# A change to a kernel

A Trainium2 kernel in raw Bass. Each change is traced through the code before it is run; then its result is given, and at the end why.

## The inputs

From the reference program:

~~~python
kernel_name = 'mk_seq_postln_d1_jaxref_r4_43dfb8'
~~~

The reference program's inputs, by name, type and shape:

~~~text
L0_attn_x: float32 [8, 1024, 256]
L0_attn_Wq: float32 [256, 1024]
L0_attn_bq: float32 [1024]
L0_attn_Wk: float32 [256, 1024]
L0_attn_bk: float32 [1024]
L0_attn_Wv: float32 [256, 1024]
L0_attn_bv: float32 [1024]
L0_attn_Wo: float32 [1024, 256]
L0_attn_bo: float32 [256]
L0_ffn_in_proj_w: float32 [768, 256]
L0_ffn_in_proj_b: float32 [768]
L0_ffn_out_proj_w: float32 [256, 256]
L0_ffn_out_proj_b: float32 [256]
L0_ffn_ln1_g: float32 [256]
L0_ffn_ln1_b: float32 [256]
L0_ffn_ln2_g: float32 [256]
L0_ffn_ln2_b: float32 [256]
L0_ffn_wg: float32 [256, 8]
L0_ffn_w1: float32 [8, 256, 1024]
L0_ffn_b1: float32 [8, 1024]
L0_ffn_w2: float32 [8, 1024, 256]
L0_ffn_b2: float32 [8, 256]
~~~

## The kernel

This version passes the check below. Parts that the changes do not touch are left out, as marked.

~~~python
from contextlib import ExitStack
import concourse.bass as bass
from concourse import mybir
F32 = mybir.dt.float32
BF16 = mybir.dt.bfloat16
ALU = mybir.AluOpType
ACT = mybir.ActivationFunctionType
AX = mybir.AxisListType
P = 128
B, S, D = 8, 1024, 256
NB = P // B
T = S // NB
CH = D // P
H, C = 16, 64
HID = H * C
HH = H // 2
HC = HH * C
MH = 4
E, FF = 8, 1024
FC = FF // P
CAP = B * S // E
EPS = 1e-5
NEG = -1e30
SPLIT = 52
ROWS = C - SPLIT
GROUPS = [(0, 4), (44, 8)] + [g for j in range(4, 24, 4) for g in ((j, 4), (44 - j, 4))]
NG = len(GROUPS)
SLOTS, VSLOTS = 4, 4
RB = 4
NRB = ROWS // RB
assert NG % SLOTS == 0 and NG % VSLOTS == 0 and ROWS == NG and sum(nj for _, nj in GROUPS) == SPLIT
FT = 4
def size(g):
    j0, nj = GROUPS[g]
    return nj * HH * (SPLIT - j0)
def slot_size(i, slots):
    return max(size(g) for g in range(i, NG, slots))
def build(nc, x, Wq, bq, Wk, bk, Wv, bv, Wo, bo, in_w, in_b, out_w, out_b, g1, be1, g2, be2, wg, w1, b1, w2, b2, out):
    with ExitStack() as ctx:
        def sb(name, shape, dt=F32):
            return ctx.enter_context(nc.sbuf_tensor("sb_" + name, shape, dt))
        def ps(name):
            return ctx.enter_context(nc.psum_tensor("ps_" + name, [P, 512], F32))
        def sems(names):
            return [ctx.enter_context(nc.semaphore(n)) for n in names.split()]
        wqkv = sb("wqkv", [P, CH, 3, HID])
# ... lines 47 to 51 left out
        BO = 3 * HID
        BV, BOUT, BE = BO + D, BO + 2 * D, BO + 3 * D
        NBIAS = BE + E * D
# ... lines 55 to 63 left out
        before = sb("before", [P, P], BF16)
        gains = sb("gains", [P, 4, D])
        scan_max = sb("scan_max", [P, HC])
        scan_min = sb("scan_min", [P, HC])
        first_of = sb("first_of", [P, E])
        NJ = max(nj for _, nj in GROUPS)
        causal = sb("causal", [P, NJ, NJ])
        minus_half = sb("minus_half", [P, FT])
        minus_later = sb("minus_later", [3, 2])
        x_in = sb("x_in", [P, D])
        xT = sb("xT", [P, CH, P])
# ... lines 75 to 80 left out
        ARENA = sum(slot_size(i, SLOTS) for i in range(SLOTS)) + sum(slot_size(i, VSLOTS) for i in range(VSLOTS))
        arena = sb("arena", [P, max(ARENA, 5 * 2048)])
# ... lines 83 to 107 left out
        var = sb("var", [P, 1])
        rstd = sb("rstd", [P, 1])
        chosen = sb("chosen", [P, T, E], BF16)
        keep = sb("keep", [P, T])
        keep4 = [sb(f"keep4_{i}", [P, FT]) for i in range(2)]
        st4 = sb("st4", [P, FT, 6])
        mv4 = sb("mv4", [P, FT, 2])
        var4 = sb("var4", [P, FT])
        rstd4 = sb("rstd4", [P, FT])
        prob, pv, at = [], [], 0
        for i in range(SLOTS):
            prob.append(arena[:, at:at + slot_size(i, SLOTS)])
# ... lines 120 to 130 left out
        bqk_raw = wide[3][0:4, 0:P]
        b2_raw = wide[4][0:3, :]
        bias_raw = prow[:].rearrange("p r h c -> p (r h c)")[0:3, 0:NBIAS]
        last = [wqkv[:, i, :, :].rearrange("p a n -> p (a n)").rearrange("p (f c d) -> p f c d", f=FT, c=3)
                for i in range(2)]
        q_ps = [ps("q0"), ps("q1")]
        v_ps = [ps("v0"), ps("v1")]
        acc_d, acc_n = ps("acc_d"), ps("acc_n")
        post, pre = ps("post"), ps("pre")
        scratch = nc.dram_tensor("scratch", [T, P, 3, D], F32, kind="Internal").ap()
# ... lines 141 to 157 left out
            "pv2_ps rden2_done o2_done o2T_ps o2T_sb out_ps y1_norm y1_gain y1_done y1_stored y1T_ps y1T_sb "
            "gate_ps lmax_done shifted_done lsum_done first_done fmax_done chosen_done gate_done "
            "moe_ps z_added z_stored")
        (rank_ps, rank_seq, keep_done, tiles_loaded0, tiles_loaded1, fin_seq, fin_var, fin_rstd, fin_out,
         out_stored0, out_stored1) = sems(
            "rank_ps rank_seq keep_done tiles_loaded0 tiles_loaded1 fin_seq fin_var fin_rstd fin_out "
            "out_stored0 out_stored1")
        loaded_e = [loaded_e0, loaded_e1]
        tiles_loaded = [tiles_loaded0, tiles_loaded1]
        out_stored = [out_stored0, out_stored1]
        xt = x.rearrange("l (t n) d -> t l n d", n=NB)
        outt = out.rearrange("l (t n) d -> t l n d", n=NB)
        def tile_of(ap, i):
            if isinstance(i, int):
                return ap[i]
            sub = ap[bass.ds(i, 1)]
            return sub.rearrange("a p c d -> (a p) c d")
        def by_head(ap, w=C):
            return ap.rearrange("p (h c) -> p h c", c=w)
        def group(buf, g):
            j0, nj = GROUPS[g]
            return buf[:, 0:size(g)].rearrange("p (j h i) -> p j h i", j=nj, h=HH)
        def row(ap):
            return ap.rearrange("(a n) -> a n", a=1)
        PLAN = {
# ... lines 183 to 187 left out
            "dve": [{3: ["fin"], 5: ["r"], 6: ["x2"], 7: ["pre_k"], 8: ["pre_q", "qk"], 9: ["pre_m"], 10: ["sc"]},
                    {0: ["pT"], 1: ["pv2"], 3: ["fin", "r2"], 4: ["y1"], 6: ["gate", "pre_k"], 7: ["pre_q", "gate_"],
                     8: ["pre_m", "moe0"], 10: ["moe1"]}],
            "pool": [{5: ["r"]}, {3: ["r2"]}],
        }
        def stages(eng, half, k, old, post_tile, next_half):
            for name in PLAN[eng][half].get(k, []):
                if next_half if name.startswith("pre") else old if name in ("fin", "at") else post_tile:
                    yield name
        def all_periods(eng, period):
            period(0, 0, new=True, old=False, post_tile=False, next_half=True)
            period(0, 1, new=True, old=True, post_tile=False, next_half=True)
            with eng.Fori(1, T - 1) as t:
                period(t, 0, new=True, old=True, post_tile=True, next_half=True)
                period(t, 1, new=True, old=True, post_tile=True, next_half=True)
            period(T - 1, 0, new=True, old=True, post_tile=True, next_half=True)
            period(T - 1, 1, new=True, old=True, post_tile=True, next_half=False)
            period(T, 0, new=False, old=True, post_tile=True, next_half=False)
            period(T, 1, new=False, old=False, post_tile=True, next_half=False)
        def behind(t, half, k, lag):
            if k >= lag:
                return t, half, k - lag
            return (t, 0, k - lag + NG) if half else (t - 1, 1, k - lag + NG)
        def halves(t, half):
            return t * 2 + half
        def nth(t, half, g):
            return t * (2 * NG) + (half * NG + g + 1)
        def wait(eng, sem, value):
            if not isinstance(value, int) or value > 0:
                eng.wait_ge(sem, value)
        block = ctx.enter_context(nc.Block())
        @block.sync
        def _(sp):
            for i, w in enumerate((Wq, Wk, Wv)):
                sp.dma_start(wqkv[:, :, i, :], w.rearrange("(c p) n -> p c n", p=P)).then_inc(loaded_w, 16)
            sp.dma_start(x_in[:], xt[0]).then_inc(x_loaded, 16)
            sp.dma_start(in_w_raw, in_w.rearrange("(r p) d -> p r d", p=P)).then_inc(loaded_raw, 16)
# ... lines 225 to 239 left out
            with sp.Fori(1, E // 2) as pair:
                for i in range(2):
                    e = pair * 2 + i
                    sp.wait_ge(we_ps, pair * 2 + (i - 1))
                    sp.dma_start(w1s[i], tile_of(w1.rearrange("e (c p) f -> e p c f", p=P), e)).then_inc(loaded_e[i], 16)
                    sp.dma_start(w2s[i], tile_of(w2.rearrange("e (c p) d -> e p c d", p=P), e)).then_inc(loaded_e[i], 16)
            def period(t, half, new, old, post_tile, next_half):
                if half == 0 and new and next_half and not (isinstance(t, int) and t == T - 1):
                    sp.wait_ge(xT_ps, t + 1)
                    sp.dma_start(x_in[:], tile_of(xt, t + 1)).then_inc(x_loaded, 16)
                if not post_tile:
                    return
                if half == 0:
                    wait(sp, r_done, t * 2 - 2)
                    sp.dma_start(x_res[:], tile_of(xt, t - 1)).then_inc(res_loaded, 16)
                    sp.wait_ge(x2_done, t)
                    sp.dma_start(tile_of(scratch, t - 1)[:, 0, :], x2[:]).then_inc(x2_stored, 16)
                else:
                    sp.wait_ge(y1_done, t)
                    sp.dma_start(tile_of(scratch, t - 1)[:, 1, :], y1[:]).then_inc(y1_stored, 16)
                    sp.wait_ge(z_added, t * 8)
                    sp.dma_start(tile_of(scratch, t - 1)[:, 2, :], z[:]).then_inc(z_stored, 16)
            all_periods(sp, period)
            sp.wait_ge(x2_stored, 16 * T)
            sp.wait_ge(y1_stored, 16 * T)
            sp.wait_ge(z_stored, 16 * T)
            sp.wait_ge(rank_ps, 3)
            def load(i, b):
                sp.dma_start(last[i].rearrange("p f c d -> p f (c d)"),
                             scratch[bass.ds(b * FT, FT)].rearrange("t p c d -> p t (c d)")).then_inc(tiles_loaded[i], 16)
            def store(i, b):
                sp.wait_ge(fin_out, b + 1)
                for f in range(FT):
                    sp.dma_start(tile_of(outt, b * FT + f), last[i][:, f, 0, :]).then_inc(out_stored[i], 16)
            load(0, 0)
            load(1, 1)
            with sp.Fori(0, T // FT // 2 - 1) as pair:
                for i in range(2):
                    store(i, pair * 2 + i)
                    sp.wait_ge(out_stored[i], pair * (16 * FT) + 16 * FT)
                    load(i, pair * 2 + (i + 2))
            for i in range(2):
                store(i, T // FT - 2 + i)
            for i in range(2):
                sp.wait_ge(out_stored[i], 16 * FT * (T // FT // 2))
        @block.gpsimd
        def _(pool):
            done = [0]
            def link(ins):
                ins.then_inc(pool_seq, 1)
                done[0] += 1
                pool.wait_ge(pool_seq, done[0])
            link(nc.gpsimd.memset(ident[:], 1.0))
            link(nc.gpsimd.affine_select(out=ident[:], in_=ident[:], compare_op=ALU.is_equal, fill=0.0, base=0,
                                         pattern=[[-1, P]], channel_multiplier=1))
            link(nc.gpsimd.memset(same_n[:], NEG))
            for l in range(-(B - 1), B):
                link(nc.gpsimd.affine_select(out=same_n[:], in_=same_n[:], compare_op=ALU.not_equal, fill=0.0,
                                             base=l * NB, pattern=[[-1, P]], channel_multiplier=1))
            blocks = [m[:].rearrange("p (l n) -> p l n", n=NB) for m in (entry, before)]
            link(nc.gpsimd.memset(entry[:], 1.0))
            link(nc.gpsimd.affine_select(out=blocks[0], in_=blocks[0], compare_op=ALU.is_ge, fill=0.0, base=0,
                                         pattern=[[-NB, B], [0, NB]], channel_multiplier=1))
            link(nc.gpsimd.affine_select(out=blocks[0], in_=blocks[0], compare_op=ALU.is_ge, fill=0.0, base=NB - 1,
                                         pattern=[[NB, B], [0, NB]], channel_multiplier=-1))
            link(nc.gpsimd.affine_select(out=earlier[:], in_=entry[:], compare_op=ALU.is_ge, fill=0.0, base=-1,
                                         pattern=[[1, P]], channel_multiplier=-1))
            link(nc.gpsimd.memset(before[:], 1.0))
            link(nc.gpsimd.affine_select(out=blocks[1], in_=blocks[1], compare_op=ALU.is_ge, fill=0.0, base=-1,
                                         pattern=[[NB, B], [0, NB]], channel_multiplier=-1))
            link(nc.gpsimd.memset(minus_later[:], -1.0))
            for part in range(2):
                link(nc.gpsimd.affine_select(out=minus_later[:, part:part + 1], in_=minus_later[:, part:part + 1],
                                             compare_op=ALU.is_ge, fill=0.0, base=-1 - part, pattern=[[0, 1]],
                                             channel_multiplier=1))
            link(nc.gpsimd.memset(minus_half[:], -0.5))
            link(nc.gpsimd.memset(causal[:], 0.0))
            link(nc.gpsimd.affine_select(out=causal[:], in_=causal[:], compare_op=ALU.is_ge, fill=NEG, base=0,
                                         pattern=[[-1, NJ], [1, NJ]], channel_multiplier=0))
            nc.gpsimd.memset(ones3[:], 1.0).then_inc(consts_ready, 1)
            pool.wait_ge(bias_ready, 2)
            nc.gpsimd.memset(prow[:], 0.0).then_inc(rows_zero, 1)
            def period(t, half, new, old, post_tile, next_half):
                for k in range(NG):
                    if new:
                        n, (j0, nj) = nth(t, half, k), GROUPS[k]
                        p = group(prob[k % SLOTS], k)
                        if k == 0:
                            pool.wait_ge(m_ready, halves(t, half) + 1)
                        pool.wait_ge(b_done, n)
                        nc.gpsimd.tensor_tensor(
                            p, p, by_head(negm[half][:])[:, :, j0:SPLIT].unsqueeze(1).broadcast_to([P, nj, HH, SPLIT - j0]),
                            ALU.add).then_inc(a_added, 1)
                        pool.wait_ge(a_added, n)
                        corner = p[:, :, :, 0:nj]
                        nc.gpsimd.tensor_tensor(corner, corner, causal[:, 0:nj, 0:nj].unsqueeze(2).broadcast_to([P, nj, HH, nj]),
                                                ALU.add).then_inc(a_done, 1)
                    for name in stages("pool", half, k, old, post_tile, next_half):
                        if name in ("r", "r2"):
                            pool.wait_ge(var_ready, t * 2 - (1 if name == "r" else 0))
                            nc.gpsimd.tensor_tensor(rstd[:], var[:], minus_half[:, 0:1], ALU.pow).then_inc(rstd_ready, 1)
            all_periods(pool, period)
            with pool.Fori(0, T // FT) as b:
                for i in range(2):
                    pool.wait_ge(fin_var, b * 2 + (i + 1))
                    nc.gpsimd.tensor_tensor(rstd4[:], var4[:], minus_half[:], ALU.pow).then_inc(fin_rstd, 1)
        @block.tensor
        def _(pe):
            mm = nc.tensor.matmul
# ... lines 349 to 384 left out
            def bias(bank, at, n):
                mm(bank[:, 0:n], ones3[:], bias3[:, at:at + n], start=True, stop=False)
            def project(bank, half, which):
                bias(bank, which * HID + half * HC, HC)
                for c in range(CH):
                    ins = mm(bank[:], xT[:, c, :], wqkv[:, c, which, half * HC:(half + 1) * HC], start=False, stop=(c == CH - 1))
                return ins
            def prepare(name, t, half):
                tn, hn = (t, 1) if half == 0 else (t + 1, 0)
                n = halves(tn, hn)
                if name == "pre_x":
                    pe.wait_ge(x_loaded, tn * 16 + 16)
                    wait(pe, k_sb, n)
                    for c in range(CH):
                        ins = nc.tensor.transpose(pre[:, c * P:(c + 1) * P], x_in[:, c * P:(c + 1) * P], ident[:])
                    ins.then_inc(xT_ps, 1)
                if name == "pre_k":
                    if hn == 0:
                        pe.wait_ge(xT_sb, tn + 1)
                    else:
                        wait(pe, z_added, t * 8 - 8)
                        wait(pe, k_sb, n)
                    project(pre, hn, 1).then_inc(k_ps, 1)
                if name == "pre_q":
                    wait(pe, qrow_ready, n - 1)
                    wait(pe, b_done, nth(t, half, 0) - 1)
                    wait(pe, m_ready, n - 1)
                    project(q_ps[hn], hn, 0).then_inc(q_ready, 1)
                if name == "pre_v":
                    wait(pe, e_done, nth(t, half, 0) - 1)
                    wait(pe, rowe_done, n * NRB - NRB)
                    project(v_ps[hn], hn, 2).then_inc(v_ready, 1)
            def sums(t, half, g, acc, buf, ready, done):
                pe.wait_ge(ready, nth(t, half, g))
                nj, j0 = GROUPS[g][1], GROUPS[g][0]
                for j in range(nj):
                    ins = mm(by_head(acc[:])[:, :, j0:SPLIT], ident[:], group(buf, g)[:, j], start=(g == 0 and j == 0),
                             stop=(g == NG - 1 and j == nj - 1), skip_group_check=True)
                ins.then_inc(done, 1)
            def denominators(t, half, g):
                if g == 0:
                    wait(pe, recip_done, halves(t, half))
                sums(t, half, g, acc_d, prob[g % SLOTS], p_done, d_done)
            def numerators(t, half, g):
                if g == 0:
                    wait(pe, finish_done, halves(t, half))
                sums(t, half, g, acc_n, pv[g % VSLOTS], e_done, f_done)
            def transposes(bank, src, n, done):
                for c in range(n):
                    ins = nc.tensor.transpose(bank[:, c * P:(c + 1) * P], src(c), ident[:])
                ins.then_inc(done, 1)
# ... lines 436 to 519 left out
                prepare(name, -1, 1)
            def period(t, half, new, old, post_tile, next_half):
                for k in range(NG):
                    if new if k >= 3 else old:
                        denominators(*behind(t, half, k, 3))
                    for name in stages("pe", half, k, old, post_tile, next_half):
                        prepare(name, t, half)
                        work(name, t, half)
                    if new if k >= 4 else old:
                        numerators(*behind(t, half, k, 4))
            all_periods(pe, period)
            pe.wait_ge(chosen_done, T)
            pe.wait_ge(m_ready, 2 * T)
            pe.wait_ge(e_done, 2 * T * NG)
            for m, bank in zip((earlier, entry, before), (q_ps[0], q_ps[1], v_ps[0])):
                mm(bank[:], m[:], chosen[:].rearrange("p t e -> p (t e)"), start=True, stop=True).then_inc(rank_ps, 1)
        @block.scalar
        def _(act):
# ... lines 538 to 562 left out
            def copy_out(ps_sem, n, dst, src, done):
                act.wait_ge(ps_sem, n)
                nc.scalar.copy(dst, src).then_inc(done, 1)
            def prepare(name, t, half):
                tn, hn = (t, 1) if half == 0 else (t + 1, 0)
                n = halves(tn, hn)
                if name == "pre_x":
                    copy_out(xT_ps, tn + 1, xT[:].rearrange("p c n -> p (c n)"), pre[:, 0:D], xT_sb)
                if name == "pre_k":
                    act.wait_ge(k_ps, n + 1)
                    wait(act, b_done, nth(t, half, 0) - 1)
                    wait(act, kscan, n * 2 - 2)
                    nc.scalar.mul(k8[hn][:], pre[:], 0.125).then_inc(k_sb, 1)
            def work(name, t):
                if name == "exp2":
                    act.wait_ge(max_done, t)
                    for h in range(MH):
                        ins = go(sc[:, h, :], sc[:, h, :], ACT.Exp, bias=nmx[:, h:h + 1], accum_out=den2[:, h:h + 1])
                    ins.then_inc(exp2_done, 1)
                if name == "x2":
                    copy_out(x2T_ps, t, x2T[:].rearrange("p c n -> p (c n)"), post[:, 0:D], x2T_sb)
                if name == "v2":
                    copy_out(v2_ps, t, v2[:], post[:, 0:D], v2_sb)
                if name == "pT":
                    copy_out(pT_ps, t, pT[:].rearrange("p h n -> p (h n)"), post[:], pT_sb)
                if name == "o2T":
                    copy_out(o2T_ps, t, o2T[:].rearrange("p c n -> p (c n)"), post[:, 0:D], o2T_sb)
                if name == "y1T":
                    copy_out(y1T_ps, t, y1T[:].rearrange("p c n -> p (c n)"), post[:, 0:D], y1T_sb)
                if name == "gate":
                    act.wait_ge(shifted_done, t)
                    go(expd[:], shifted[:], ACT.Exp, accum_out=lsum[:]).then_inc(lsum_done, 1)
            prepare("pre_x", -1, 1)
            prepare("pre_k", -1, 1)
            act.wait_ge(rows_zero, 1)
            def period(t, half, new, old, post_tile, next_half):
                for k in range(NG):
                    if new if k >= 1 else old:
                        te, he, g = behind(t, half, k, 1)
                        act.wait_ge(a_done, nth(te, he, g))
                        p = prob[g % SLOTS]
                        go(p, p, ACT.Exp).then_inc(p_done, 1) if size(g) == p.shape[1] else \
                            go(p[:, 0:size(g)], p[:, 0:size(g)], ACT.Exp).then_inc(p_done, 1)
                    if new:
                        n, i = halves(t, half), SPLIT + k
                        if k == 0:
                            act.wait_ge(k_sb, n + 1)
                            act.wait_ge(qrow_ready, n + 1)
                            act.wait_ge(m_ready, n + 1)
                            wait(act, finish_done, n - 1)
                        if k % RB == 0:
                            wait(act, rowf_done, n * NRB - NRB + (k // RB + 1))
                        for h in range(HH):
                            ins = go(prow[:, k, h, 0:i + 1], k8[half][:, h * C:h * C + i + 1], ACT.Exp,
                                     bias=negm[half][:, h * C + i:h * C + i + 1], scale=qrow[half][:, h, k:k + 1],
                                     accum_out=drow[half][:, h, k:k + 1])
                        ins.then_inc(row_done, 1)
                    for name in stages("act", half, k, old, post_tile, next_half):
                        if name == "at":
                            c0 = 4 * (1 - half)
                            if half == 1:
                                wait(act, wo_ps, t)
                            copy_out(at_ps, halves(t, half), attnT[:, c0:c0 + 4, :].rearrange("p c n -> p (c n)"), post[:], at_sb)
                        prepare(name, t, half)
                        work(name, t)
            all_periods(act, period)
        @block.vector
        def _(dve):
            tt, stt, ts = nc.vector.tensor_tensor, nc.vector.scalar_tensor_tensor, nc.vector.tensor_scalar
            done = [0]
            def link(ins):
                ins.then_inc(dve_seq, 1)
                done[0] += 1
                dve.wait_ge(dve_seq, done[0])
# ... lines 637 to 666 left out
            def prepare(name, t, half):
                tn, hn = (t, 1) if half == 0 else (t + 1, 0)
                n = halves(tn, hn)
                if name == "pre_k":
                    dve.wait_ge(k_sb, n + 1)
                    nc.vector.tensor_tensor_scan(kmax[:], scan_max[:], k8[hn][:], 0.0, ALU.add, ALU.max).then_inc(kscan, 1)
                    nc.vector.tensor_tensor_scan(kmin[:], scan_min[:], k8[hn][:], 0.0, ALU.add, ALU.min).then_inc(kscan, 1)
                if name == "pre_q":
                    dve.wait_ge(q_ready, n + 1)
                    wait(dve, row_done, n * ROWS - ROWS)
                    nc.vector.tensor_copy(qrow[hn][:], by_head(q_ps[hn][:])[:, :, SPLIT:C]).then_inc(qrow_ready, 1)
                    dve.wait_ge(kscan, n * 2 + 2)
                    for buf in (kmax, kmin):
                        stt(out=buf[:], in0=q_ps[hn][:], scalar=-1.0, in1=buf[:], op0=ALU.mult, op1=ALU.mult).then_inc(mprod, 1)
                if name == "pre_m":
                    dve.wait_ge(mprod, n * 2 + 2)
                    wait(dve, a_added, nth(t, half, 0) - 1)
                    tt(negm[hn][:], kmax[:], kmin[:], ALU.min).then_inc(m_ready, 1)
# ... lines 685 to 696 left out
            def times_v(t, half, g):
                (j0, nj), n = GROUPS[g], nth(t, half, g)
                w = SPLIT - j0
                if g == 0:
                    dve.wait_ge(v_ready, halves(t, half) + 1)
                dve.wait_ge(p_done, n)
                wait(dve, f_done, n - VSLOTS)
                tt(group(pv[g % VSLOTS], g), group(prob[g % SLOTS], g),
                   by_head(v_ps[half][:])[:, :, j0:j0 + nj].rearrange("p h j -> p j h").unsqueeze(3).broadcast_to([P, nj, HH, w]),
                   ALU.mult).then_inc(e_done, 1)
            def rows_times_v(t, half, b):
                dve.wait_ge(v_ready, halves(t, half) + 1)
                dve.wait_ge(row_done, halves(t, half) * ROWS + (b + 1) * RB)
                p = prow[:, b * RB:(b + 1) * RB]
                tt(p, p, by_head(v_ps[half][:]).unsqueeze(1).broadcast_to([P, RB, HH, C]), ALU.mult).then_inc(rowe_done, 1)
            def rows_sum(t, half, b):
                dve.wait_ge(rowe_done, halves(t, half) * NRB + (b + 1))
                nc.vector.tensor_reduce(nrow[:, :, b * RB:(b + 1) * RB].rearrange("p h r -> p r h"),
                                        prow[:, b * RB:(b + 1) * RB], AX.X, ALU.add).then_inc(rowf_done, 1)
# ... lines 716 to 722 left out
            def finish(t, half):
                n = halves(t, half)
                dve.wait_ge(recip_done, n)
                dve.wait_ge(f_done, n * NG)
                dve.wait_ge(rowf_done, n * NRB)
                wait(dve, at_ps, n - 1)
                tt(attn[:, :, 0:SPLIT], by_head(acc_n[:])[:, :, 0:SPLIT], rden[:, :, 0:SPLIT], ALU.mult)
                tt(attn[:, :, SPLIT:C], nrow[:], rden[:, :, SPLIT:C], ALU.mult).then_inc(finish_done, 1)
# ... lines 731 to 811 left out
            prepare("pre_k", -1, 1)
            prepare("pre_q", -1, 1)
            prepare("pre_m", -1, 1)
            def period(t, half, new, old, post_tile, next_half):
                for k in range(NG):
                    if new:
                        product(t, half, k)
                    if k == 1 and old:
                        rows_times_v(*behind(t, half, 0, 1)[:2], NRB - 1)
                    if k in (5, 9) and new:
                        rows_times_v(t, half, (k - 5) // 4)
                    if new if k >= 3 else old:
                        times_v(*behind(t, half, k, 3))
                    if k == 2 and old:
                        reciprocals(t, half)
                    if k == 2 and old:
                        rows_sum(*behind(t, half, 0, 1)[:2], NRB - 1)
                    if k in (6, 10) and new:
                        rows_sum(t, half, (k - 6) // 4)
                    for name in stages("dve", half, k, old, post_tile, next_half):
                        if name == "fin":
                            finish(t, half)
                        prepare(name, t, half)
                        work(name, t)
            all_periods(dve, period)
            done[0] = 0
            def rlink(ins):
                ins.then_inc(rank_seq, 1)
                done[0] += 1
                dve.wait_ge(rank_seq, done[0])
            def by_expert(ap):
                return ap.rearrange("p (t e) -> p e t", e=E)
            restart, count, total, rank = k8[0], kmax, kmin, k8[1]
# ... lines 845 to 852 left out
            rlink(tt(by_head(rank[:], T), by_head(rank[:], T), first[:].unsqueeze(2).broadcast_to([P, E, T]), ALU.add))
            rlink(stt(out=by_head(total[:], T), in0=by_head(rank[:], T), scalar=float(CAP),
                      in1=by_expert(chosen[:].rearrange("p t e -> p (t e)")), op0=ALU.is_lt, op1=ALU.mult))
            nc.vector.tensor_reduce(keep[:], total[:].rearrange("p (e t) -> p t e", e=E), AX.X, ALU.add).then_inc(keep_done, 1)
            dve.wait_ge(keep_done, 1)
            PER = 10
            with dve.Fori(0, T // FT // 2) as pair:
                for i in range(2):
                    b = pair * 2 + i
                    buf = last[i]
                    X, Y, Z = (buf[:, :, c, :] for c in range(3))
                    seq = [0]
                    def flink(ins):
                        ins.then_inc(fin_seq, 1)
                        seq[0] += 1
                        dve.wait_ge(fin_seq, b * PER + seq[0])
                    def stats(nth_time):
                        for f in range(FT):
                            ins = nc.vector.bn_stats(st4[:, f, :], Z[:, f, :])
                        flink(ins)
                        nc.vector.memset(var4[:], EPS)
                        for f in range(FT):
                            ins = nc.vector.bn_aggr(mv4[:, f, :], st4[:, f, :])
                        flink(ins)
                        tt(var4[:], mv4[:, :, 1], var4[:], ALU.add).then_inc(fin_var, 1)
                        dve.wait_ge(fin_rstd, b * 2 + nth_time)
                    dve.wait_ge(tiles_loaded[i], pair * 16 + 16)
                    flink(nc.vector.tensor_copy(keep4[i][:], keep[:, bass.ds(b * FT, FT)]))
                    for f in range(FT):
                        ins = stt(out=Z[:, f, :], in0=Z[:, f, :], scalar=keep4[i][:, f:f + 1], in1=Y[:, f, :],
                                  op0=ALU.mult, op1=ALU.add)
                    flink(ins)
                    stats(1)
                    for f in range(FT):
                        ins = ts(Z[:, f, :], Z[:, f, :], mv4[:, f, 0:1], rstd4[:, f:f + 1], ALU.subtract, ALU.mult)
                    flink(ins)
                    flink(tt(Z, Z, gains[:, 2, :].unsqueeze(1).broadcast_to([P, FT, D]), ALU.mult))
                    flink(tt(Z, Z, gains[:, 3, :].unsqueeze(1).broadcast_to([P, FT, D]), ALU.add))
                    flink(tt(Z, Z, X, ALU.add))
                    stats(2)
                    for f in range(FT):
                        ins = ts(X[:, f, :], Z[:, f, :], mv4[:, f, 0:1], rstd4[:, f:f + 1], ALU.subtract, ALU.mult)
                    ins.then_inc(fin_out, 1)
_INS = ["L0_attn_x", "L0_attn_Wq", "L0_attn_bq", "L0_attn_Wk", "L0_attn_bk", "L0_attn_Wv", "L0_attn_bv", "L0_attn_Wo",
        "L0_attn_bo", "L0_ffn_in_proj_w", "L0_ffn_in_proj_b", "L0_ffn_out_proj_w", "L0_ffn_out_proj_b", "L0_ffn_ln1_g",
        "L0_ffn_ln1_b", "L0_ffn_ln2_g", "L0_ffn_ln2_b", "L0_ffn_wg", "L0_ffn_w1", "L0_ffn_b1", "L0_ffn_w2", "L0_ffn_b2"]
def kernel(**inputs):
# ... lines 900 to 905 left out
    for name in _INS:
        a = _np.ascontiguousarray(inputs[name])
        arrays[f"in_{name}_dram"] = a
        args.append(nc.dram_tensor(f"in_{name}_dram", a.shape, _mybir.dt.from_np(a.dtype), kind="ExternalInput").ap())
    args.append(nc.dram_tensor("out_0_dram", (B, S, D), _mybir.dt.float32, kind="ExternalOutput").ap())
# ... lines 911 to 914 left out
~~~

## The check

Each version is built for the chip and then run in the instruction-level simulator with its race detector on. The run must end, and the outputs must be finite and agree with the reference within bounds. A version can fail by a data race, a semaphore race, a deadlock, NaN or inf, wrong values, a read of memory that it has not written, or a refusal by the build. The simulator fills memory that was never written with NaN and refuses most reads of bytes that still belong to an earlier tile.

## Change 1, to the kernel above

~~~diff
--- before.py
+++ after.py
@@ -29,7 +29,9 @@
 RB = 4
 NRB = ROWS // RB
 assert NG % SLOTS == 0 and NG % VSLOTS == 0 and ROWS == NG and sum(nj for _, nj in GROUPS) == SPLIT
-FT = 4
+FT = 2
+NBAT, NBUF = T // FT, 8
+LAG2 = 3
 def size(g):
     j0, nj = GROUPS[g]
     return nj * HH * (SPLIT - j0)
@@ -68,7 +70,7 @@
         first_of = sb("first_of", [P, E])
         NJ = max(nj for _, nj in GROUPS)
         causal = sb("causal", [P, NJ, NJ])
-        minus_half = sb("minus_half", [P, FT])
+        minus_half = sb("minus_half", [P, 2 * FT])
         minus_later = sb("minus_later", [3, 2])
         x_in = sb("x_in", [P, D])
         xT = sb("xT", [P, CH, P])
@@ -108,12 +110,13 @@
         var = sb("var", [P, 1])
         rstd = sb("rstd", [P, 1])
         chosen = sb("chosen", [P, T, E], BF16)
-        keep = sb("keep", [P, T])
-        keep4 = [sb(f"keep4_{i}", [P, FT]) for i in range(2)]
-        st4 = sb("st4", [P, FT, 6])
-        mv4 = sb("mv4", [P, FT, 2])
-        var4 = sb("var4", [P, FT])
-        rstd4 = sb("rstd4", [P, FT])
+        keep = sb("keep", [P, T + FT])
+        keep_b = [sb(f"keep_b_{i}", [P, FT]) for i in range(2)]
+        stats = sb("stats", [P, 2, FT, 6])
+        mean_var = [sb(f"mean_var_{i}", [P, 2, FT, 2]) for i in range(2)]
+        varf = [sb(f"varf_{i}", [P, 2, FT]) for i in range(2)]
+        rstdf = [sb(f"rstdf_{i}", [P, 2, FT]) for i in range(2)]
+        shiftf = [sb(f"shiftf_{i}", [P, 2, FT]) for i in range(2)]
         prob, pv, at = [], [], 0
         for i in range(SLOTS):
             prob.append(arena[:, at:at + slot_size(i, SLOTS)])
@@ -131,8 +134,10 @@
         bqk_raw = wide[3][0:4, 0:P]
         b2_raw = wide[4][0:3, :]
         bias_raw = prow[:].rearrange("p r h c -> p (r h c)")[0:3, 0:NBIAS]
-        last = [wqkv[:, i, :, :].rearrange("p a n -> p (a n)").rearrange("p (f c d) -> p f c d", f=FT, c=3)
-                for i in range(2)]
+        def batches(ap):
+            return [ap[:, i * FT * 3 * D:(i + 1) * FT * 3 * D].rearrange("p (f c d) -> p f c d", f=FT, c=3)
+                    for i in range(NBUF // 2)]
+        last = batches(wqkv[:].rearrange("p c w n -> p (c w n)")) + batches(arena)
         q_ps = [ps("q0"), ps("q1")]
         v_ps = [ps("v0"), ps("v1")]
         acc_d, acc_n = ps("acc_d"), ps("acc_n")
@@ -158,13 +163,11 @@
             "pv2_ps rden2_done o2_done o2T_ps o2T_sb out_ps y1_norm y1_gain y1_done y1_stored y1T_ps y1T_sb "
             "gate_ps lmax_done shifted_done lsum_done first_done fmax_done chosen_done gate_done "
             "moe_ps z_added z_stored")
-        (rank_ps, rank_seq, keep_done, tiles_loaded0, tiles_loaded1, fin_seq, fin_var, fin_rstd, fin_out,
-         out_stored0, out_stored1) = sems(
-            "rank_ps rank_seq keep_done tiles_loaded0 tiles_loaded1 fin_seq fin_var fin_rstd fin_out "
-            "out_stored0 out_stored1")
+        (rank_ps, rank_seq, keep_done, keep_copied, fin_seq, fin_var, fin_rstd, fin_shift, fin_norm1, fin_gain, fin_y2, fin_out) = sems(
+            "rank_ps rank_seq keep_done keep_copied fin_seq fin_var fin_rstd fin_shift fin_norm1 fin_gain fin_y2 fin_out")
         loaded_e = [loaded_e0, loaded_e1]
-        tiles_loaded = [tiles_loaded0, tiles_loaded1]
-        out_stored = [out_stored0, out_stored1]
+        tiles_loaded = [ctx.enter_context(nc.semaphore(f"tiles_loaded{i}")) for i in range(NBUF)]
+        out_stored = [ctx.enter_context(nc.semaphore(f"out_stored{i}")) for i in range(NBUF)]
         xt = x.rearrange("l (t n) d -> t l n d", n=NB)
         outt = out.rearrange("l (t n) d -> t l n d", n=NB)
         def tile_of(ap, i):
@@ -188,6 +191,7 @@
             "dve": [{3: ["fin"], 5: ["r"], 6: ["x2"], 7: ["pre_k"], 8: ["pre_q", "qk"], 9: ["pre_m"], 10: ["sc"]},
                     {0: ["pT"], 1: ["pv2"], 3: ["fin", "r2"], 4: ["y1"], 6: ["gate", "pre_k"], 7: ["pre_q", "gate_"],
                      8: ["pre_m", "moe0"], 10: ["moe1"]}],
+            "dve_early": [{}, {}],
             "pool": [{5: ["r"]}, {3: ["r2"]}],
         }
         def stages(eng, half, k, old, post_tile, next_half):
@@ -215,6 +219,23 @@
         def wait(eng, sem, value):
             if not isinstance(value, int) or value > 0:
                 eng.wait_ge(sem, value)
+        def kinds(s):
+            lo = 1 if isinstance(s, int) and s >= NBAT else 0
+            hi = 1 if isinstance(s, int) and s < LAG2 else 2
+            return slice(lo, hi)
+        def last_pass(eng, step, end):
+            for i in range(NBUF):
+                step(i, i)
+            with eng.Fori(1, NBAT // NBUF) as turn:
+                for i in range(NBUF):
+                    step(turn * NBUF + i, i)
+            for s in range(NBAT, end):
+                step(s, s % NBUF)
+        def wait_normalised(eng, s):
+            if isinstance(s, int) and s < 0:
+                return
+            eng.wait_ge(fin_norm1, min(s + 1, NBAT) if isinstance(s, int) else s + 1)
+            wait(eng, fin_out, s - LAG2 + 1)
         block = ctx.enter_context(nc.Block())
         @block.sync
         def _(sp):
@@ -244,6 +265,14 @@
                     sp.dma_start(w1s[i], tile_of(w1.rearrange("e (c p) f -> e p c f", p=P), e)).then_inc(loaded_e[i], 16)
                     sp.dma_start(w2s[i], tile_of(w2.rearrange("e (c p) d -> e p c d", p=P), e)).then_inc(loaded_e[i], 16)
             def period(t, half, new, old, post_tile, next_half):
+                if isinstance(t, int) and t == T and half == 0:
+                    sp.wait_ge(v_ready, 2 * T)
+                    sp.wait_ge(q_ready, 2 * T)
+                    sp.wait_ge(x2_stored, 16 * (T - 1))
+                    sp.wait_ge(y1_stored, 16 * (T - 1))
+                    sp.wait_ge(z_stored, 16 * (T - 1))
+                    for i in range(NBUF // 2):
+                        load(i, i)
                 if half == 0 and new and next_half and not (isinstance(t, int) and t == T - 1):
                     sp.wait_ge(xT_ps, t + 1)
                     sp.dma_start(x_in[:], tile_of(xt, t + 1)).then_inc(x_loaded, 16)
@@ -259,29 +288,44 @@
                     sp.dma_start(tile_of(scratch, t - 1)[:, 1, :], y1[:]).then_inc(y1_stored, 16)
                     sp.wait_ge(z_added, t * 8)
                     sp.dma_start(tile_of(scratch, t - 1)[:, 2, :], z[:]).then_inc(z_stored, 16)
+            def load(i, b):
+                src = scratch[b * FT:(b + 1) * FT] if isinstance(b, int) else scratch[bass.ds(b * FT, FT)]
+                sp.dma_start(last[i].rearrange("p f c d -> p f (c d)"),
+                             src.rearrange("t p c d -> p t (c d)")).then_inc(tiles_loaded[i], 16)
+            def store(i, b):
+                sp.wait_ge(fin_out, b + 1)
+                for f in range(FT):
+                    sp.dma_start(tile_of(outt, b * FT + f), last[i][:, f, 0, :]).then_inc(out_stored[i], 16)
             all_periods(sp, period)
             sp.wait_ge(x2_stored, 16 * T)
             sp.wait_ge(y1_stored, 16 * T)
             sp.wait_ge(z_stored, 16 * T)
-            sp.wait_ge(rank_ps, 3)
-            def load(i, b):
-                sp.dma_start(last[i].rearrange("p f c d -> p f (c d)"),
-                             scratch[bass.ds(b * FT, FT)].rearrange("t p c d -> p t (c d)")).then_inc(tiles_loaded[i], 16)
-            def store(i, b):
-                sp.wait_ge(fin_out, b + 1)
-                for f in range(FT):
-                    sp.dma_start(tile_of(outt, b * FT + f), last[i][:, f, 0, :]).then_inc(out_stored[i], 16)
-            load(0, 0)
-            load(1, 1)
-            with sp.Fori(0, T // FT // 2 - 1) as pair:
-                for i in range(2):
-                    store(i, pair * 2 + i)
-                    sp.wait_ge(out_stored[i], pair * (16 * FT) + 16 * FT)
-                    load(i, pair * 2 + (i + 2))
-            for i in range(2):
-                store(i, T // FT - 2 + i)
-            for i in range(2):
-                sp.wait_ge(out_stored[i], 16 * FT * (T // FT // 2))
+            sp.wait_ge(d_done, 2 * T * NG)
+            sp.wait_ge(f_done, 2 * T * NG)
+            for i in range(NBUF // 2, NBUF):
+                load(i, i)
+            for b in range(NBUF):
+                store(b, b)
+                if b > 0:
+                    sp.wait_ge(out_stored[b - 1], 16 * FT)
+                    load(b - 1, b - 1 + NBUF)
+            with sp.Fori(1, NBAT // NBUF - 1) as turn:
+                for i in range(NBUF):
+                    if i == 0:
+                        store(0, turn * NBUF)
+                        sp.wait_ge(out_stored[NBUF - 1], turn * (16 * FT))
+                        load(NBUF - 1, turn * NBUF + (NBUF - 1))
+                    else:
+                        store(i, turn * NBUF + i)
+                        sp.wait_ge(out_stored[i - 1], turn * (16 * FT) + 16 * FT)
+                        load(i - 1, turn * NBUF + (i - 1 + NBUF))
+            for i in range(NBUF):
+                store(i, NBAT - NBUF + i)
+                if i == 0:
+                    sp.wait_ge(out_stored[NBUF - 1], (NBAT // NBUF - 1) * 16 * FT)
+                    load(NBUF - 1, NBAT - 1)
+            for i in range(NBUF):
+                sp.wait_ge(out_stored[i], 16 * FT * (NBAT // NBUF))
         @block.gpsimd
         def _(pool):
             done = [0]
@@ -339,10 +383,19 @@
                             pool.wait_ge(var_ready, t * 2 - (1 if name == "r" else 0))
                             nc.gpsimd.tensor_tensor(rstd[:], var[:], minus_half[:, 0:1], ALU.pow).then_inc(rstd_ready, 1)
             all_periods(pool, period)
-            with pool.Fori(0, T // FT) as b:
-                for i in range(2):
-                    pool.wait_ge(fin_var, b * 2 + (i + 1))
-                    nc.gpsimd.tensor_tensor(rstd4[:], var4[:], minus_half[:], ALU.pow).then_inc(fin_rstd, 1)
+            def step(s, i):
+                pool.wait_ge(fin_var, s + 1)
+                wait_normalised(pool, s - 2)
+                k = kinds(s)
+                nc.gpsimd.tensor_tensor(rstdf[i % 2][:, k], varf[i % 2][:, k],
+                                        minus_half[:].rearrange("p (k f) -> p k f", k=2)[:, k], ALU.pow).then_inc(fin_rstd, 1)
+                if not isinstance(s, int) or 0 < s <= NBAT:
+                    z_b = last[(i - 1) % NBUF][:, :, 2, :]
+                    pool.wait_ge(fin_norm1, s)
+                    nc.gpsimd.tensor_tensor(z_b, z_b, gains[:, 2, :].unsqueeze(1).broadcast_to([P, FT, D]), ALU.mult).then_inc(fin_gain, 1)
+                    pool.wait_ge(fin_gain, s)
+                    nc.gpsimd.tensor_tensor(z_b, z_b, gains[:, 3, :].unsqueeze(1).broadcast_to([P, FT, D]), ALU.add).then_inc(fin_y2, 1)
+            last_pass(pool, step, NBAT + LAG2)
         @block.tensor
         def _(pe):
             mm = nc.tensor.matmul
@@ -520,12 +573,14 @@
                 prepare(name, -1, 1)
             def period(t, half, new, old, post_tile, next_half):
                 for k in range(NG):
+                    if k == 3 and old:
+                        numerators(*behind(t, half, k, 4))
                     if new if k >= 3 else old:
                         denominators(*behind(t, half, k, 3))
                     for name in stages("pe", half, k, old, post_tile, next_half):
                         prepare(name, t, half)
                         work(name, t, half)
-                    if new if k >= 4 else old:
+                    if k != 3 and (new if k >= 4 else old):
                         numerators(*behind(t, half, k, 4))
             all_periods(pe, period)
             pe.wait_ge(chosen_done, T)
@@ -597,12 +652,6 @@
             act.wait_ge(rows_zero, 1)
             def period(t, half, new, old, post_tile, next_half):
                 for k in range(NG):
-                    if new if k >= 1 else old:
-                        te, he, g = behind(t, half, k, 1)
-                        act.wait_ge(a_done, nth(te, he, g))
-                        p = prob[g % SLOTS]
-                        go(p, p, ACT.Exp).then_inc(p_done, 1) if size(g) == p.shape[1] else \
-                            go(p[:, 0:size(g)], p[:, 0:size(g)], ACT.Exp).then_inc(p_done, 1)
                     if new:
                         n, i = halves(t, half), SPLIT + k
                         if k == 0:
@@ -625,7 +674,22 @@
                             copy_out(at_ps, halves(t, half), attnT[:, c0:c0 + 4, :].rearrange("p c n -> p (c n)"), post[:], at_sb)
                         prepare(name, t, half)
                         work(name, t)
+                    if new if k >= 1 else old:
+                        te, he, g = behind(t, half, k, 1)
+                        act.wait_ge(a_done, nth(te, he, g))
+                        p = prob[g % SLOTS]
+                        go(p, p, ACT.Exp).then_inc(p_done, 1) if size(g) == p.shape[1] else \
+                            go(p[:, 0:size(g)], p[:, 0:size(g)], ACT.Exp).then_inc(p_done, 1)
             all_periods(act, period)
+            def step(s, i):
+                act.wait_ge(fin_shift, s + 1)
+                for kind in range(2)[kinds(s)]:
+                    z_b, out_b = last[(i - LAG2 * kind) % NBUF][:, :, 2, :], last[(i - LAG2 * kind) % NBUF][:, :, 2 - 2 * kind, :]
+                    for f in range(FT):
+                        ins = go(out_b[:, f], z_b[:, f], ACT.Identity, bias=shiftf[i % 2][:, kind, f:f + 1],
+                                 scale=rstdf[i % 2][:, kind, f:f + 1])
+                    ins.then_inc(fin_out if kind else fin_norm1, 1)
+            last_pass(act, step, NBAT + LAG2)
         @block.vector
         def _(dve):
             tt, stt, ts = nc.vector.tensor_tensor, nc.vector.scalar_tensor_tensor, nc.vector.tensor_scalar
@@ -812,6 +876,12 @@
             prepare("pre_k", -1, 1)
             prepare("pre_q", -1, 1)
             prepare("pre_m", -1, 1)
+            def run_stages(plan, t, half, k, old, post_tile, next_half):
+                for name in stages(plan, half, k, old, post_tile, next_half):
+                    if name == "fin":
+                        finish(t, half)
+                    prepare(name, t, half)
+                    work(name, t)
             def period(t, half, new, old, post_tile, next_half):
                 for k in range(NG):
                     if new:
@@ -820,6 +890,7 @@
                         rows_times_v(*behind(t, half, 0, 1)[:2], NRB - 1)
                     if k in (5, 9) and new:
                         rows_times_v(t, half, (k - 5) // 4)
+                    run_stages("dve_early", t, half, k, old, post_tile, next_half)
                     if new if k >= 3 else old:
                         times_v(*behind(t, half, k, 3))
                     if k == 2 and old:
@@ -828,11 +899,7 @@
                         rows_sum(*behind(t, half, 0, 1)[:2], NRB - 1)
                     if k in (6, 10) and new:
                         rows_sum(t, half, (k - 6) // 4)
-                    for name in stages("dve", half, k, old, post_tile, next_half):
-                        if name == "fin":
-                            finish(t, half)
-                        prepare(name, t, half)
-                        work(name, t)
+                    run_stages("dve", t, half, k, old, post_tile, next_half)
             all_periods(dve, period)
             done[0] = 0
             def rlink(ins):
@@ -853,46 +920,55 @@
             rlink(tt(by_head(rank[:], T), by_head(rank[:], T), first[:].unsqueeze(2).broadcast_to([P, E, T]), ALU.add))
             rlink(stt(out=by_head(total[:], T), in0=by_head(rank[:], T), scalar=float(CAP),
                       in1=by_expert(chosen[:].rearrange("p t e -> p (t e)")), op0=ALU.is_lt, op1=ALU.mult))
-            nc.vector.tensor_reduce(keep[:], total[:].rearrange("p (e t) -> p t e", e=E), AX.X, ALU.add).then_inc(keep_done, 1)
+            nc.vector.memset(keep[:, T:], 0.0)
+            nc.vector.tensor_reduce(keep[:, 0:T], total[:].rearrange("p (e t) -> p t e", e=E), AX.X, ALU.add).then_inc(keep_done, 1)
             dve.wait_ge(keep_done, 1)
-            PER = 10
-            with dve.Fori(0, T // FT // 2) as pair:
-                for i in range(2):
-                    b = pair * 2 + i
-                    buf = last[i]
-                    X, Y, Z = (buf[:, :, c, :] for c in range(3))
-                    seq = [0]
-                    def flink(ins):
-                        ins.then_inc(fin_seq, 1)
-                        seq[0] += 1
-                        dve.wait_ge(fin_seq, b * PER + seq[0])
-                    def stats(nth_time):
-                        for f in range(FT):
-                            ins = nc.vector.bn_stats(st4[:, f, :], Z[:, f, :])
-                        flink(ins)
-                        nc.vector.memset(var4[:], EPS)
-                        for f in range(FT):
-                            ins = nc.vector.bn_aggr(mv4[:, f, :], st4[:, f, :])
-                        flink(ins)
-                        tt(var4[:], mv4[:, :, 1], var4[:], ALU.add).then_inc(fin_var, 1)
-                        dve.wait_ge(fin_rstd, b * 2 + nth_time)
-                    dve.wait_ge(tiles_loaded[i], pair * 16 + 16)
-                    flink(nc.vector.tensor_copy(keep4[i][:], keep[:, bass.ds(b * FT, FT)]))
+            LINKS = 3
+            def keep_of(s, i):
+                nc.vector.tensor_copy(keep_b[i % 2][:], keep[:, s * FT:(s + 1) * FT] if isinstance(s, int) else
+                                      keep[:, bass.ds(s * FT, FT)]).then_inc(keep_copied, 1)
+            def step(s, i):
+                k = kinds(s)
+                seq = [1]
+                def flink(ins):
+                    ins.then_inc(fin_seq, 1)
+                    seq[0] += 1
+                    dve.wait_ge(fin_seq, s * LINKS + seq[0])
+                if k.start == 0:
+                    dve.wait_ge(keep_copied, s + 1)
+                    dve.wait_ge(tiles_loaded[i], 16 if isinstance(s, int) else (s - i) * (16 // NBUF) + 16)
                     for f in range(FT):
-                        ins = stt(out=Z[:, f, :], in0=Z[:, f, :], scalar=keep4[i][:, f:f + 1], in1=Y[:, f, :],
-                                  op0=ALU.mult, op1=ALU.add)
-                    flink(ins)
-                    stats(1)
+                        ins = stt(out=last[i][:, f, 2, :], in0=last[i][:, f, 2, :], scalar=keep_b[i % 2][:, f:f + 1],
+                                  in1=last[i][:, f, 1, :], op0=ALU.mult, op1=ALU.add)
+                if k.stop == 2 and not (isinstance(s, int) and s == NBAT + LAG2):
+                    dve.wait_ge(fin_y2, s - LAG2 + 1)
+                    before = last[(i - LAG2) % NBUF]
+                    ins = tt(before[:, :, 2, :], before[:, :, 2, :], before[:, :, 0, :], ALU.add)
+                if not (isinstance(s, int) and s == NBAT + LAG2):
+                    ins.then_inc(fin_seq, 1)
+                if not isinstance(s, int) or s > 0:
+                    j, kb = (i - 1) % 2, kinds(s - 1)
+                    dve.wait_ge(fin_rstd, s)
+                    wait_normalised(dve, s - 3)
+                    stt(out=shiftf[j][:, kb], in0=mean_var[j][:, kb, :, 0], scalar=-1.0, in1=rstdf[j][:, kb],
+                        op0=ALU.mult, op1=ALU.mult).then_inc(fin_shift, 1)
+                if isinstance(s, int) and s == NBAT + LAG2:
+                    return
+                dve.wait_ge(fin_seq, s * LINKS + 1)
+                for kind in range(2)[k]:
                     for f in range(FT):
-                        ins = ts(Z[:, f, :], Z[:, f, :], mv4[:, f, 0:1], rstd4[:, f:f + 1], ALU.subtract, ALU.mult)
-                    flink(ins)
-                    flink(tt(Z, Z, gains[:, 2, :].unsqueeze(1).broadcast_to([P, FT, D]), ALU.mult))
-                    flink(tt(Z, Z, gains[:, 3, :].unsqueeze(1).broadcast_to([P, FT, D]), ALU.add))
-                    flink(tt(Z, Z, X, ALU.add))
-                    stats(2)
+                        ins = nc.vector.bn_stats(stats[:, kind, f, :], last[(i - LAG2 * kind) % NBUF][:, f, 2, :])
+                flink(ins)
+                nc.vector.memset(varf[i % 2][:], EPS)
+                for kind in range(2)[k]:
                     for f in range(FT):
-                        ins = ts(X[:, f, :], Z[:, f, :], mv4[:, f, 0:1], rstd4[:, f:f + 1], ALU.subtract, ALU.mult)
-                    ins.then_inc(fin_out, 1)
+                        ins = nc.vector.bn_aggr(mean_var[i % 2][:, kind, f, :], stats[:, kind, f, :])
+                flink(ins)
+                tt(varf[i % 2][:, k], mean_var[i % 2][:, k, :, 1], varf[i % 2][:, k], ALU.add).then_inc(fin_var, 1)
+                if k.start == 0:
+                    keep_of(s + 1, i + 1)
+            keep_of(0, 0)
+            last_pass(dve, step, NBAT + LAG2 + 1)
 _INS = ["L0_attn_x", "L0_attn_Wq", "L0_attn_bq", "L0_attn_Wk", "L0_attn_bk", "L0_attn_Wv", "L0_attn_bv", "L0_attn_Wo",
         "L0_attn_bo", "L0_ffn_in_proj_w", "L0_ffn_in_proj_b", "L0_ffn_out_proj_w", "L0_ffn_out_proj_b", "L0_ffn_ln1_g",
         "L0_ffn_ln1_b", "L0_ffn_ln2_g", "L0_ffn_ln2_b", "L0_ffn_wg", "L0_ffn_w1", "L0_ffn_b1", "L0_ffn_w2", "L0_ffn_b2"]
~~~

### Trace

1. Hunks in order.
- `FT` 4→2, with new `NBAT`, `NBUF=8`, `LAG2=3`; `minus_half` is widened.
- New small tiles `keep_b`, `stats`, `mean_var`, `varf`, `rstdf`, `shiftf`; `keep` grows by FT.
- `last` becomes eight buffers, four in `wqkv` and four in `arena`.
- Semaphores are added; there are eight `tiles_loaded` and eight `out_stored`.
- An empty `dve_early` plan; helpers `kinds`, `last_pass`, `wait_normalised`.
- Sync: four early loads in period T, the rest later; the `rank_ps` wait is removed.
- Pool: pow plus gain and bias per step. PE: group 11's numerators move ahead of group 0's denominators at k=3. ScalarE: the group Exp moves to the end of the k body; new Identity steps. VectorE: new `step`.

2. Sizes. NB=16, T=64, NBAT=32, NG=ROWS=12, NRB=3. A batch is 2·3·256=1536 floats. `wqkv` has 2·3·1024=6144 floats, exactly four batches. `arena` has at least 5·2048=10240 floats and four batches need 6144. Tile growth is tens of bytes.

3. Early loads into `wqkv`: can a projection still read it? Period T half 0 waits `v_ready` and `q_ready` at 128. `prepare` in period (63,0) gives n=127, so these are the last V and Q projections. The PE plan is not printed, so the place of the last `pre_k` rests on the stage order; VectorE runs `pre_k` before `pre_q`, and the Trainium skill's TensorE page states that matmuls complete in program order. The loads read tiles 0..7; the waits at 16·63 on all three store semaphores cover every store issued so far, and tile 63's later stores touch other rows. These waits need nothing that Sync issues later: the stages of period 63 use tile 62's residual load, already issued.

4. Arena loads. The last readers of `prob` are the denominators (`d_done`) and `times_v` (`e_done`); readers of `pv` are the numerators (`f_done`, which waits `e_done`). Both final counts, 2·64·12, are awaited. Was the removed `rank_ps` wait guarding something else? The printed rank code uses `k8`, `kmax`, `kmin`, `first`, `chosen`, `keep`, the masks `earlier`, `entry` and `before`, and PSUM banks, none of them in `last`; lines 845 to 852 are left out.

5. Buffer reuse on Sync. Batches 0..7 load first. Loop b=1..7 loads 8..14 into buffers 0..6 after `out_stored[b-1]`≥32. Turn 1, i=0: `out_stored[7]`≥32, load 15. i=1: `out_stored[0]`≥64, load 16. Turn 2 ends with batch 30. The tail awaits `out_stored[7]`≥96 and loads 31. Each buffer receives four batches, and the final count 128 is right. `fin_out` for a batch follows every earlier reader of its X, Y and Z through the step chain.

6. VectorE counts. Step 0: keep_copied≥1, supplied by `keep_of(0,0)`; one stt increments `fin_seq` to 1; two flinks make 3. Step 3 performs stt for batch 3 and tt for batch 0, with one increment on the later. In a looped step s=turn·8+i the tile wait is (s−i)·2+16 = 16(turn+1). Step 32 does only batch 29, in `last[(0-3)%8]`=`last[5]`, and 29 mod 8 is 5. Step 35 only emits the shift of step 34. `keep_of(32)` reads `keep[:,64:66]`, which the new memset writes before the `keep_done` increment on the same queue.

7. Does an unlinked memset before a linked instruction leave a read open? For `varf`: memset, then the bn_aggr run whose last member increments; VectorE's queue is strict FIFO by the skill's PSUM page, and the wait follows. The final tt is therefore behind both.

8. Two-slot scratch tiles.
- `varf[s%2]` is overwritten after `fin_rstd`≥s, so Pool step s−2 has read it.
- `rstdf[s%2]` is overwritten by Pool after `wait_normalised(s-2)`: `fin_norm1`≥s−1 and `fin_out`≥s−4. ScalarE step s−2 produces exactly those counts, and it waited for `fin_shift`≥s−1, so VectorE's read is finished too.
- `shiftf` of step s−1 is written after `wait_normalised(s-3)`, the previous user of that parity.
- `mean_var` is reread one step later on VectorE, with `fin_seq` waits before its next overwrite. `stats` is single, but the second flink ends each use.

9. Batch data across engines. Z: VectorE stt, then stats, `fin_var`, Pool pow, `fin_shift`, ScalarE normalise in place, `fin_norm1`, Pool multiply, `fin_gain`, Pool add, `fin_y2`, VectorE add of X three steps later. VectorE step s waits `fin_y2`≥s−2, which Pool step s−2 supplies from batch s−3. For s=34 that is 32, and Pool step 32 is the last gain step. The arithmetic z·rstd − mean·rstd equals the old subtract and multiply; kind 1 writes X, which Sync stores. `gains` is read on Pool in SBUF, ordered through VectorE's semaphores.

10. Could the final pipeline lock? VectorE s needs Pool s−1's pow; that needs VectorE s−1's `fin_var` and ScalarE s−3. Pool s's gain needs ScalarE s−1, which needs VectorE s's shift, which needs Pool s−1. Pool s−1's pow precedes its gain, so all arrows lead backwards. At step 35, `wait_normalised(32)` asks for 32 and 30, both reached by ScalarE step 32.

11. PE reorder at k=3. Numerators g=11 need `e_done` from VectorE k=2. The following denominators g=0 need `recip_done`, which VectorE issues after that `times_v`, so in a full period the moved wait adds no dependency beyond one that already held. At k=3 the condition `old` matches the former one, so none is lost or doubled. Period T half 0 skips the denominators and keeps the numerators.

12. ScalarE reorder. Exp g=k−1 now follows row k and the stages of k. Does row 8 starve? It needs rows_sum of the previous half at VectorE k=2, whose `times_v` g=11 needs Exp at ScalarE k=0. Row 0 needs `qrow_ready`, `m_ready` and `finish_done` from the previous period. VectorE k needs `p_done` of g=k−3, issued at ScalarE k−2, so a stage at k would lock only if it depended on VectorE or PE work at k+2 or later in the loop. ScalarE's plan is left out; printed VectorE places such as `sc` at 10 suggest no such lead.

13. Forms. `go` with `scale` and `bias` is already called so for rows. Local `before` in VectorE's `step` does not touch PE's name. Whether `stats` collides with an unseen name cannot be seen in the printed lines.

14. Weighing. No fault follows. The riskiest new access is the DMA into `wqkv` while period T still runs; `sp.wait_ge(v_ready, 2 * T)` and the `q_ready` wait close it. The residual risk is the unseen ScalarE and PE stage plan. Forecast: it should pass.

Verdict before the run: it passes the check (chance of passing: 83 in 100).

### Result

The version passed the check.

## Why change 1 passed

A near version failed with a data race:

~~~text
RaceCondition: Single-core race (core 0)
READ(sb_keep_b_0) without proper synchronization with prior op WRITE(sb_keep_b_0) which is DVE instruction #7338, but this READ is only synchronized with DVE instructions through #7337.
Prior Instruction I-4764 : DVE TensorCopy wait:S[keep_done]>=1 out=[dt.float32@sb_keep_b_0_set:[[2, 128], [1, 2]]] in=[dt.float32@sb_keep_set:[[66, 128], [1, 2]]] 
[cut]
~~~

From that version to this one:

~~~diff
--- before.py
+++ after.py
@@ -164,6 +164,6 @@
             "gate_ps lmax_done shifted_done lsum_done first_done fmax_done chosen_done gate_done "
             "moe_ps z_added z_stored")
-        (rank_ps, rank_seq, keep_done, fin_seq, fin_var, fin_rstd, fin_shift, fin_norm1, fin_gain, fin_y2, fin_out) = sems(
-            "rank_ps rank_seq keep_done fin_seq fin_var fin_rstd fin_shift fin_norm1 fin_gain fin_y2 fin_out")
+        (rank_ps, rank_seq, keep_done, keep_copied, fin_seq, fin_var, fin_rstd, fin_shift, fin_norm1, fin_gain, fin_y2, fin_out) = sems(
+            "rank_ps rank_seq keep_done keep_copied fin_seq fin_var fin_rstd fin_shift fin_norm1 fin_gain fin_y2 fin_out")
         loaded_e = [loaded_e0, loaded_e1]
         tiles_loaded = [ctx.enter_context(nc.semaphore(f"tiles_loaded{i}")) for i in range(NBUF)]
@@ -927,5 +927,5 @@
             def keep_of(s, i):
                 nc.vector.tensor_copy(keep_b[i % 2][:], keep[:, s * FT:(s + 1) * FT] if isinstance(s, int) else
-                                      keep[:, bass.ds(s * FT, FT)])
+                                      keep[:, bass.ds(s * FT, FT)]).then_inc(keep_copied, 1)
             def step(s, i):
                 k = kinds(s)
@@ -936,4 +936,5 @@
                     dve.wait_ge(fin_seq, s * LINKS + seq[0])
                 if k.start == 0:
+                    dve.wait_ge(keep_copied, s + 1)
                     dve.wait_ge(tiles_loaded[i], 16 if isinstance(s, int) else (s - i) * (16 // NBUF) + 16)
                     for f in range(FT):
~~~

The easiest place to break is `keep_b`. `keep_of` copies two columns of `keep` into `keep_b[i % 2]`, and the next batch's `stt` reads them as its per-partition `scalar`, on the same VectorE queue. Queue order does not make that read safe: the Trainium skill's VectorE page states that a `[P,1]` result used as the next op's scalar operand is read stale when no semaphore stands between.

Here the copy ends in `.then_inc(keep_copied, 1)`, and step s runs `dve.wait_ge(keep_copied, s + 1)` before its `stt`. `keep_of(0, 0)` gives 1 before step 0, and step s gives s+2 for step s+1, so each wait names exactly the copy it needs.

The near version lacks that increment and that wait. Its message names the write as a `TensorCopy` into `sb_keep_b_0` that carries `wait:S[keep_done]>=1` and reads a 66-column `keep`, so it is likely `keep_of(0, 0)`. The read, likely step 0's `stt`, is synchronized only through DVE #7337, one short of the copy at #7338. The three differing places are the semaphore's declaration, the increment and the wait.

The overwrite of a `keep_b` slot two batches later comes after `fin_seq` waits that follow the earlier `stt`.

On a chip. No chip run of this version is shown, and a pass in the simulator leaves that open.

The trace in hindsight. The forecast was right. Step 6 holds the deciding count, "keep_copied≥1, supplied by `keep_of(0,0)`", but treats it as bookkeeping; step 14 names the DMA into `wqkv` as riskiest instead.

Step 8 is true where it says "`fin_norm1`≥s−1 and `fin_out`≥s−4. ScalarE step s−2 produces exactly those counts". `wait_normalised(pool, s - 2)` waits `fin_out` for (s−2)−3+1 = s−4, and ScalarE step s−2, whose kind 1 handles batch s−5, does bring it to s−4; so the counts hold. One clause of step 1 is false: "`minus_half` is widened". `[P, FT]` at `FT = 4` and `[P, 2 * FT]` at `FT = 2` are both four columns wide, so its size is unchanged; nothing in the forecast rests on it.

Steps 3, 12 and 13 rested partly on left-out plan lines or names; the pass settles those doubts for the simulator only.

To carry over. When a rewrite moves a small copy one step ahead of the VectorE instruction that uses it as a scalar operand, check that between the two stands a wait for the increment of that copy or of a later VectorE compute instruction (or for an increment that another engine issued after such a wait), or an explicit drain; the shared queue is not enough.
